# A change to a kernel

A Trainium2 kernel in raw Bass. Each change is traced through the code before it is run; then its result is given, and at the end why.

## The inputs

The reference program's inputs, by name, type and shape:

~~~text
x: float32 [2, 256, 256]
ctx_1024: float32 [2, 4096, 256]
mask_BxS2_bk0: bool [2, 4096]
mask_BxS2_ik0: int32 [2, 4096]
L0_xattn_Wq: float32 [256, 256]
L0_xattn_bq: float32 [256]
L0_xattn_Wk: float32 [256, 256]
L0_xattn_bk: float32 [256]
L0_xattn_Wv: float32 [256, 256]
L0_xattn_bv: float32 [256]
L0_xattn_Wo: float32 [256, 256]
L0_xattn_bo: float32 [256]
L0_attn_scale1: float32 [256]
L0_attn_scale2: float32 [256]
L0_attn_gamma: float32 [256]
L0_attn_qkv_w: float32 [768, 256]
L0_attn_proj_w: float32 [256, 256]
L0_attn_proj_b: float32 [256]
L0_attn_conv1_w: float32 [512, 256]
L0_attn_conv1_b: float32 [512]
L0_attn_conv2_w: float32 [256, 512]
L0_attn_conv2_b: float32 [256]
L0_ffn_w1_w: float32 [1024, 256]
L0_ffn_w1_s: float32 [1024]
L0_ffn_w2_w: float32 [1024, 256]
L0_ffn_w2_s: float32 [1024]
L0_ffn_h1_w: float32 [1024, 1024]
L0_ffn_h1_s: float32 [1024]
L0_ffn_h2_w: float32 [1024, 1024]
L0_ffn_h2_s: float32 [1024]
L0_ffn_w3_w: float32 [256, 1024]
L0_ffn_w3_s: float32 [256]
L1_xattn_Wq: float32 [256, 256]
L1_xattn_bq: float32 [256]
L1_xattn_Wk: float32 [256, 256]
L1_xattn_bk: float32 [256]
L1_xattn_Wv: float32 [256, 256]
L1_xattn_bv: float32 [256]
L1_attn_Wq: float32 [256, 256]
L1_attn_Wk: float32 [256, 256]
L1_attn_Wv: float32 [256, 256]
L1_attn_gamma: float32 [1]
L1_ffn_gate_w: float32 [8, 256]
L1_ffn_w_gate: float32 [8, 128, 256]
L1_ffn_w_up: float32 [8, 128, 256]
L1_ffn_w_down: float32 [8, 256, 128]
L2_xattn_Wq: float32 [256, 256]
L2_xattn_bq: float32 [256]
L2_xattn_Wk: float32 [256, 256]
L2_xattn_bk: float32 [256]
L2_xattn_Wv: float32 [256, 256]
L2_xattn_bv: float32 [256]
L2_attn_W_k: float32 [256, 256]
L2_attn_W_v: float32 [256, 256]
L2_attn_W_o: float32 [256, 256]
L2_ffn_router_w: float32 [256, 8]
L2_ffn_router_b: float32 [8]
L2_ffn_routed_w1: float32 [8, 256, 128]
L2_ffn_routed_w3: float32 [8, 256, 128]
L2_ffn_routed_w2: float32 [8, 128, 256]
L2_ffn_shared_w1: float32 [2, 256, 128]
L2_ffn_shared_w3: float32 [2, 256, 128]
L2_ffn_shared_w2: float32 [2, 128, 256]
L3_xattn_q_w: float32 [256, 256]
L3_xattn_q_b: float32 [256]
L3_xattn_k_w: float32 [256, 256]
L3_xattn_k_b: float32 [256]
L3_xattn_v_w: float32 [256, 256]
L3_xattn_v_b: float32 [256]
L3_attn_Wq: float32 [256, 256]
L3_attn_Wk: float32 [256, 256]
L3_attn_Wv: float32 [512, 256]
L3_attn_Wg: float32 [512, 256]
L3_attn_Wo: float32 [256, 512]
L3_attn_gnorm_w: float32 [128]
L3_ffn_wq: float32 [256, 256]
L3_ffn_bq: float32 [256]
L3_ffn_wk: float32 [256, 256]
L3_ffn_bk: float32 [256]
L3_ffn_wv: float32 [256, 256]
L3_ffn_bv: float32 [256]
L3_ffn_wo: float32 [256, 256]
L3_ffn_bo: float32 [256]
L3_ffn_ln1_g: float32 [256]
L3_ffn_ln1_b: float32 [256]
L3_ffn_ln2_g: float32 [256]
L3_ffn_ln2_b: float32 [256]
L3_ffn_wr: float32 [256, 8]
L3_ffn_w1: float32 [8, 256, 1024]
L3_ffn_b1: float32 [8, 1024]
L3_ffn_w2: float32 [8, 1024, 256]
L3_ffn_b2: float32 [8, 256]
~~~

## The kernel

This version passes the check below. Parts that the changes do not touch are left out, as marked.

~~~python
import itertools
from contextlib import ExitStack
import numpy as np
import concourse.bass as bass
from concourse import mybir
ALU = mybir.AluOpType
ACT = mybir.ActivationFunctionType
F32 = mybir.dt.float32
BF16 = mybir.dt.bfloat16
U8 = mybir.dt.uint8
I32 = mybir.dt.int32
F32R = mybir.dt.float32r
AX = mybir.AxisListType.X
T = 512
KEYS = 4096
# ... lines 16 to 50 left out
    def then_inc(self, *a):
        return self
# ... lines 53 to 57 left out
class Program:
# ... lines 59 to 61 left out
    def inc(self, what, *point, by=1):
        what = f"{self.name}_{what}"
        self.count[what] = self.count.get(what, 0) + by
        assert self.at.get(point, (what,))[0] == what, point
        self.latest = self.at[point] = (what, self.count[what])
        return self.semaphore(what), by
# ... lines 68 to 71 left out
    def lands(self, what, *point):
        return self.inc(what, *point, by=16)
    def end(self, stage):
        self.at["end", self.name, stage] = self.latest
    def wait_ge(self, *points):
        need = {}
        for p in points:
            if p is None:
                continue
            what, value = self.at.get(p, (None, 0))
            assert what or type(self.e) is Silent, p
            if value > max(self.seen.get(what, 0), need.get(what, 0)):
                need[what] = value
        for what, value in need.items():
            self.seen[what] = value
            self.e.wait_ge(self.semaphore(what), value)
    def wait_last(self):
        what, value = self.latest
# ... lines 90 to 110 left out
        before = [p for b in slot for p in self.banks.busy.get(b, ())]
# ... lines 112 to 126 left out
def perceiver(nc, pack, x_in, ctx_n, ctx_t, mask0, mask1, rows9, out):
    with ExitStack() as ctx:
# ... lines 129 to 131 left out
        def both(name, shape):
# ... lines 133 to 135 left out
        CT, CTr = both("CT", [128, 2, 8192])
        CN, CNr = both("CN", [128, 64, 256])
        X = sb("X", [128, 4, 256])
        H, Hr = both("H", [128, 4, 256])
        HT, HTr = both("HT", [128, 2, 512])
        CST = sb("CST", [128, SPAN["c"][1]])
        SM = sb("SM", [128, 1200])
        AR, ARr = both("AR", [128, 15640])
        CNf = CN[:].rearrange("p a b -> p (a b)")
        CNrf = CNr[:].rearrange("p a b -> p (a b)")
        CTf = CT[:].rearrange("p a b -> p (a b)")
# ... lines 147 to 154 left out
        def view(base, off, *shape):
            n = int(np.prod(shape))
            a = base[:, off:off + n]
            if len(shape) == 2:
                a = a.rearrange("p (a b) -> p a b", b=shape[1])
            if len(shape) == 3:
                a = a.rearrange("p (a b c) -> p a b c", b=shape[1], c=shape[2])
            if len(shape) == 4:
                a = a.rearrange("p (a b c d) -> p a b c d", b=shape[1], c=shape[2], d=shape[3])
            return a
# ... lines 165 to 214 left out
        def norm_dve(dv, s, src, dst, mv, rs, *points, name="h", scale=1.0, eps=1e-5):
# ... lines 216 to 220 left out
            for i in range(4):
                dv.wait_ge((name + "_rs", s))
                ve.tensor_scalar(dst[:, i, :], src[:, i, :], mv[:, i, 0:1], rs[:, i:i + 1], ALU.subtract,
# ... lines 224 to 239 left out
                ac.e.activation(junk[:, i, :], src[:, i, :], ACT.Square, accum_out=ss[:, i:i + 1]).then_inc(
                    *ac.inc("square", name + "_ss", s, i))
            ac.wait_ge((name + "_inv", s))
            ac.e.activation(rs, rs, ACT.Sqrt).then_inc(*ac.inc("root", name + "_rs", s))
        def rms_dve(dv, s, name, src, dst, ss, rs):
            ve = dv.e
            dv.wait_ge(*[(name + "_ss", s, i) for i in range(4)])
            ve.tensor_scalar(rs, ss, 1.0, 0.0, ALU.mult, ALU.add).then_inc(*dv.inc("norm", name + "_var", s))
            dv.wait_ge((name + "_var", s))
            ve.reciprocal(rs, rs).then_inc(*dv.inc("norm", name + "_inv", s))
            for i in range(4):
                dv.wait_ge((name + "_rs", s))
                ve.tensor_scalar(dst[:, i, :], src[:, i, :], rs[:, i:i + 1], None, ALU.mult).then_inc(
                    *dv.inc("norm", name, s, i))
        def turn_pe(pe, s, name, src, rows, gone):
            for i in range(4):
                b, before = PB.take((name, s, i), *gone(i))
                pe.wait_ge(*before, (rows, s, i), ("cst",))
                pe.e.transpose(PS[:, b, 0:128], src[:, i, 0:128], ident)
                pe.e.transpose(PS[:, b, 128:256], src[:, i, 128:256], ident).then_inc(
                    *pe.inc("turned", name + "_ps", s, i))
        def turn_out(pr, s, name, dst, which):
            for i in range(which, 4, 2):
                pr.wait_ge((name + "_ps", s, i))
                copy = pr.e.copy if which else pr.e.tensor_copy
                copy(dst[:, :, tok(i)], bank(name, s, i)[:, 0:256].rearrange("p (k t) -> p k t", k=2)).then_inc(
                    *pr.inc("turn", name, s, i))
        def turn_all(pe, s, name, src, rows):
            turn_pe(pe, s, name, src, rows, lambda i: [(name, s, i)])
        def add_row_pool(pl, s, row, *points):
            for i in range(4):
                pl.wait_ge(*points)
                pl.e.tensor_tensor(X[:, i, :], X[:, i, :], row, ALU.add).then_inc(*pl.inc("row", "row", s, i))
        def add_x_dve(dv, s, i, use, *points):
            dv.wait_ge(*points)
            dv.e.tensor_tensor(X[:, i, :], bank(*use)[:, 0:256], X[:, i, :], ALU.add).then_inc(*dv.inc("x", "x", s, i))
            x_done(dv, s, i, ("x", s, i))
        W9, w9_load = placed("s9", CNf, 9216)
# ... lines 278 to 283 stand in the diff
        Wq9, Wk9, Wv9 = mat(W9["Wq"], 2), mat(W9["Wk"], 2), mat(W9["Wv"], 2)
        kd9 = nc.dram_tensor("k_tiles", (2, 2, 128, 4, KEYS), F32, kind="Internal").ap()
        vd9 = nc.dram_tensor("v_ones", (128, 2, 16, 576), F32, kind="Internal").ap()
        md9 = nc.dram_tensor("mask_row", (2, KEYS), F32, kind="Internal").ap()
        KEY_JOBS = [(b, m, c) for b in range(2) for m in range(2) for c in range(8)]
        JOBS = {}
        upto = {"k": 0, "v": 0}
        for place, kinds in (("b1", "kvkv"), ("t1", "k"), ("s1a", "vv"), ("s1b", "vv"), ("s1c", "v"), ("h1", "v"),
                             ("t1b", "k"), ("b2", "kv"), ("t2", "k"), ("s2", "v"), ("b3", "kk"), ("t3", "k"),
                             ("h3", "v"), ("b4", "kv"), ("t4", "k"), ("b5", "kvk"), ("t5", "v"), ("h5", "v"),
                             ("b6", "kkkk"), ("t6", "k"), ("h6", "v"), ("b7", "kvk"), ("t7", "v"),
                             ("s7", "v"), ("b8", "kvkv"), ("t8", "k"), ("r8", "v"), ("b9", "vvk"),
                             ("t9", "k"), ("s9", "kvkvvv"), ("heads", "kvkvkvkvk")):
            JOBS[place] = []
            for kind in kinds:
                JOBS[place].append((kind, upto[kind]))
                upto[kind] += 1
        assert upto == {"k": 32, "v": 32}, upto
        START_V = [n for kind, n in JOBS["s9"] if kind == "v"]
        V_SLOT = [START_V.index(n) % 4 if n in START_V else n % 2 for n in range(32)]
        V_BEFORE = [max([m for m in range(n) if V_SLOT[m] == V_SLOT[n]], default=None) for n in range(32)]
        def job_halves(kind, n):
            if kind == "k":
                b2, m, c = KEY_JOBS[n]
                s0 = b2 * KEYS + c * 512
                return [(slice(0, 512), [(Wk9[:, kt, tok(m)], CT[:, kt, s0:s0 + 512])], kt == 0, kt == 1)
                        for kt in range(2)]
            return [(slice(y * 256, y * 256 + 256), [(CT[:, kt, (2 * n + y) * 128:(2 * n + y) * 128 + 128], Wv9[:, kt, :])
                                                     for kt in range(2)], True, True) for y in range(2)]
        def job_half_pe(pe, ring, kind, n, half):
            cols, pairs, first, final = job_halves(kind, n)[half]
            if half == 0:
                b, before = ring.take(("job", kind, n), ("job", kind, n))
                pe.wait_ge(*before, ("w", 9))
            z = mm(pe.e, bank("job", kind, n)[:, cols], pairs, first, final)
            if half:
                z.then_inc(*pe.inc("keys", "job_ps", kind, n))
        def job_pe(pe, ring, kind, n):
            for half in range(2):
                job_half_pe(pe, ring, kind, n, half)
        def jobs_pe(pe, place):
            for kind, n in JOBS.get(place, ()):
                job_pe(pe, PB, kind, n)
        def job_act(ac, kind, n):
            ps = bank("job", kind, n)
            if kind == "k":
                m = KEY_JOBS[n][1]
                ac.wait_ge(("job_ps", kind, n), ("stored", kind, n - 4) if n > 3 else None)
                ac.e.activation(KR9[n % 4], ps, ACT.Identity, bias=W9["bk"][:, m:m + 1]).then_inc(
                    *ac.inc("keys", "job", kind, n))
            else:
                slot, gone = V_SLOT[n], V_BEFORE[n]
                v = VS9[slot].rearrange("p (y c) -> p y c", y=2)[:, :, 0:272].rearrange("p y (h r) -> p y h r", r=17)
                ac.wait_ge(("job_ps", kind, n), ("v_ones", slot) if gone is None else ("stored", kind, gone))
                ac.e.copy(v[:, :, :, 0:16], ps.rearrange("p (y h r) -> p y h r", y=2, r=16)).then_inc(
                    *ac.inc("keys", "job", kind, n))
        def half_pe(pe, place, y):
            n = JOBS[place][0][1]
            b, before = PB.take(("half", n, y), ("job", "v", n) if y else ("half", n))
            pe.wait_ge(*before, ("w", 9))
            mm(pe.e, PS[:, b, 0:256], [(CT[:, kt, (2 * n + y) * 128:(2 * n + y) * 128 + 128], Wv9[:, kt, :])
                                       for kt in range(2)]).then_inc(
                *(pe.inc("keys", "job_ps", "v", n) if y else pe.inc("keys", "half_ps", n)))
        def half_act(ac, place, y):
            n = JOBS[place][0][1]
            v = VS9[V_SLOT[n]].rearrange("p (y c) -> p y c", y=2)[:, y, 0:272].rearrange("p (h r) -> p h r", r=17)
            ac.wait_ge(("job_ps", "v", n) if y else ("half_ps", n), ("stored", "v", V_BEFORE[n]))
            ac.e.copy(v[:, :, 0:16], bank("half", n, y)[:, 0:256].rearrange("p (h r) -> p h r", r=16)).then_inc(
                *(ac.inc("keys", "job", "v", n) if y else ac.inc("keys", "half", n)))
        def jobs_act(ac, jobs):
            for kind, n in jobs:
                job_act(ac, kind, n)
        def job_pool(pl, kind, n):
            if kind == "v":
                return
            ge, r, head = pl.e, KR9[n % 4], KH9[n % 2]
            pl.wait_ge(("job", kind, n), ("stored", kind, n - 2) if n > 1 else None)
# ... lines 361 to 367 stand in the diff
                pl.e.memset(v[:, :, 0:272].rearrange("p y (h r) -> p y h r", r=17)[:, :, :, 16], 1.0).then_inc(
                    *pl.inc("fill", "v_ones_h", k))
                pl.wait_last()
                pl.e.memset(v[:, :, 272:288], 1.0).then_inc(*pl.inc("fill", "v_ones", k))
                pl.wait_last()
        def jobs_pool(pl, place, *points):
            for kind, n in JOBS[place]:
                if kind == "k":
                    pl.wait_ge(*points)
                job_pool(pl, kind, n)
        def job_sp(sp, kind, n):
            if kind == "k":
                b2, m, c = KEY_JOBS[n]
                sp.wait_ge(("k_rest", 9, n))
                to = kd9[b2, m, :, :, c * 512:c * 512 + 512]
                head = KH9[n % 2].bitcast(F32).unsqueeze(1).to_broadcast([128, 3, 512])
                sp.e.dma_start(to[:, 0:3, :], head).then_inc(*sp.lands(f"k_out{n % 2}", "stored", kind, n))
                sp.e.dma_start(to[:, 3, :], KR9[n % 4]).then_inc(*sp.lands(f"k_out{n % 2}", "stored", kind, n))
            else:
                sp.wait_ge(("job", kind, n))
                sp.e.dma_start(vd9[:, n // 16, n % 16, :], VS9[V_SLOT[n]]).then_inc(
                    *sp.lands(f"v_out{V_SLOT[n]}", "stored", kind, n))
        def jobs_sp(sp, *places, kinds="vk"):
            for k in kinds:
                for place in places:
                    for kind, n in JOBS[place]:
                        if kind == k:
                            job_sp(sp, kind, n)
        def begin_pe(pe, s):
            jobs_pe(pe, f"b{s}")
            after(pe, s)
        def begin_act(ac, s, rs, name="h"):
            jobs_act(ac, JOBS[f"b{s}"][:1])
            after(ac, s)
            norm_act(ac, s, rs, name)
            jobs_act(ac, JOBS[f"b{s}"][1:])
        OB = H
        W0, w0_load = placed("s0", AR, 13312)
        M_AT = 11367
        MB = view(CNf, M_AT, 2048).bitcast(BF16)
        MW = [view(CNf, M_AT + 2048 + 1024 * k, 1024).bitcast(I32) for k in range(2)]
        MU = [w.bitcast(U8) for w in MW]
        SC, TR, MR = banks.ring((0, 1), (2, 3)), banks.ring((4,), (5,)), banks.ring((6,), (7,))
        OR = banks.ring((0,), (1,), (2,), (3,))
        def tile_of(g):
            return 2 * (g // 8) + g % 2
        def part_of(g):
            return g % 8 // 2
        def chunk_of(g, h):
            return 8 * (g // 8) + 2 * part_of(g) + h
        def last_use(k):
            return 8 * (k // 8) + 2 * (k % 8 // 2) + 1, k % 2
        def xattn(s, W, scale, places, masked):
            sm_begin()
            rs_n, st, mv = sm(4), sm(4, 6), sm(4, 2)
            Wq, Wk, Wv = (mat(W[k], 2) for k in ("Wq", "Wk", "Wv"))
            w_at, ct_at, pt_at, p_at, cn_at = places
            CTH, CTR = ([view(ARr, ct_at + 2048 * k + o, 2, 512) for k in range(3)] for o in (0, 1024))
# ... lines 426 to 429 left out
            CNH = [view(a, o, 4, 256) for a, o in ((CNrf, 8192), (ARr, cn_at), (ARr, cn_at + 1024))]
# ... lines 431 to 552 left out
            def rest_of_context(pr, k, *pieces):
                pr.wait_ge(("cth", s, k))
                for kt, c in pieces or [(slice(0, 2), slice(0, 512))]:
                    z = pr.e.tensor_tensor(CTR[k % 3][:, kt, c], context_t(k)[:, kt, c], CTHf[k % 3][:, kt, c],
                                           ALU.subtract)
                z.then_inc(*pr.inc("rest", "ctr", s, k))
            def dve_part(dv):
# ... lines 560 to 579 left out
                for m in range(2):
                    dv.wait_ge(("qnh", s, m))
                    ve.tensor_tensor(QNR[:, m, :], bank("q2", s, m), QNHf[:, m, :], ALU.subtract).then_inc(
# ... lines 583 to 634 left out
                def rest_of_weights(g, h):
                    u = 2 * g + h
                    dv.wait_ge(("pth", s, g, h))
                    ve.tensor_tensor(PTR[u % 3], bank("pt", s, g, h), PTHf[u % 3], ALU.subtract).then_inc(
# ... lines 639 to 681 left out
            def act_part(ac):
                ae = ac.e
                def split_t(k):
                    ac.wait_ge(("ct", k // 2), ("s_ps", s, *last_use(k - 3)) if k > 2 else None)
                    ae.copy(CTH[k % 3], context_t(k)).then_inc(*ac.inc("head", "cth", s, k))
                def split_n(k):
                    ac.wait_ge(("cn", s, k // 8, k % 8 // 2), ("mix", s, *last_use(k - 3)) if k > 2 else None)
                    ae.copy(CNH[k % 3], context_n(k, CN)).then_inc(*ac.inc("head", "cnh", s, k))
# ... lines 690 to 760 left out
            def pool_part(pl):
                def split_n(k):
                    pl.wait_ge(("cnh", s, k))
                    for y in range(4):
                        z = pl.e.tensor_tensor(context_n(k, CNr)[:, y, :], context_n(k, CN)[:, y, :], CNHf[k % 3][:, y, :],
                                               ALU.subtract)
# ... lines 767 to 789 left out
        def load_context(sp, s, b):
            for q in range(4):
                if s or b:
                    sp.wait_ge(("mix", s, 2 * q + 1, 1) if b else ("hp_ps", 1, 7) if s == 3 else ("mix", s - 3, 9 + 2 * q, 1))
                sp.e.dma_start(CN[:, q * 8:q * 8 + 8, :], ctx_n[:, b * 32 + q * 8:b * 32 + q * 8 + 8, :]).then_inc(
                    *sp.lands(f"cn{q}", "cn", s, b, q))
        def sync_0(sp):
            se = sp.e
            se.dma_start(*cst_load).then_inc(*sp.lands("cst", "cst"))
            se.dma_start(X[:], x_in.rearrange("b (i p) d -> p (b i) d", p=128)).then_inc(*sp.lands("x_in", "x_in"))
            se.dma_start(*w0_load).then_inc(*sp.lands("w0", "w", 0))
            for b in range(2):
                se.dma_start(MW[b], mask0[b:b + 1, :].partition_broadcast(128)).then_inc(*sp.lands(f"mu{b}", "mu", b))
                for q in range(4 * b, 4 * b + 4):
                    se.dma_start(CT[:, :, q * 1024:q * 1024 + 1024], ctx_t[:, :, q * 1024:q * 1024 + 1024]).then_inc(
                        *sp.lands(f"ct{q}", "ct", q))
                if b == 0:
                    load_context(sp, 0, 0)
            se.dma_start(*w9_load).then_inc(*sp.lands("w9", "w", 9))
            se.dma_start(MI9.rearrange("p (b t) -> p b t", b=2), mask1.rearrange("b (p t) -> p b t", p=128)).then_inc(
                *sp.lands("mask1", "mask1"))
            load_context(sp, 0, 1)
            sp.wait_ge(("s_ps", 0, 15, 1))
            se.dma_start(*qkv_load).then_inc(*sp.lands("w1", "w", 1))
            se.dma_start(*s1_load).then_inc(*sp.lands("w1b", "wb", 1))
            for q in range(2):
                at = SPAN["s2"][0] + 2048 * q
                sp.wait_ge(("mix", 0, 9 + 2 * q, 1))
                se.dma_start(CNf[:, 2048 * q:2048 * q + 2048], pack[:, at:at + 2048]).then_inc(*sp.lands(f"w12_{q}", "w12", q))
        def sync_1(sp):
            sp.wait_ge(("mask_row",))
            sp.e.dma_start(md9.rearrange("b (p t) -> p b t", p=128), MB9.bitcast(F32).rearrange("p (b t) -> p b t", b=2)).then_inc(
                *sp.lands("mask_out", "mask_out"))
# ... lines 823 to 841 left out
        def pe_1(pe):
# ... lines 843 to 857 left out
            for b2, m in bm:
                b, before = PB.take(("km", 1, b2, m), ("km", 1, b2, m), ("ksum", 1, b2, m))
# ... lines 860 to 864 left out
            for b2, m in bm:
                q = QF1[:, m, b2 * 256:b2 * 256 + 256]
                b, before = PB.take(("at", 1, b2, m), ("at", 1, b2, m))
                pe.wait_ge(*before, ("km", 1, b2, m), ("ks", 1, b2, m), ("q", 1, 0), ("q", 1, 1))
# ... lines 869 to 895 left out
        def dve_1(dv):
# ... lines 897 to 910 left out
            for b2, m in bm:
                ps = bank("km", 1, b2, m)
                c = ksum[:, 2 * b2 + m:2 * b2 + m + 1]
                dv.wait_ge(("km_ps", 1, b2, m))
                ve.tensor_tensor(KM1[:, b2, m, :], ps[:, 0:128], W1["bd16"], ALU.mult).then_inc(
                    *dv.inc("mixed", "km", 1, b2, m))
# ... lines 917 to 976 left out
        def pool_1(pl):
            ge = pl.e
            weights_pool_1(pl)
            pl.wait_ge(*w1)
            ge.tensor_tensor(W1["pb"], W1["pb"], W1["gamma"], ALU.mult).then_inc(*pl.inc("row", "pbg", 1))
            ge.tensor_tensor(W1["c2b"], W1["c2b"], W1["gamma"], ALU.mult).then_inc(*pl.inc("row", "c2g", 1))
            for i in range(4):
                pl.wait_ge(("h", 1, i), ("pbg", 1))
                ge.tensor_tensor(HB1[:, i, :], H[:, i, :], W1["pb"], ALU.add).then_inc(*pl.inc("row", "hb", 1, i))
            jobs_pool(pl, "b1", *[("zt", 1, i, 1) for i in range(4)])
            jobs_pool(pl, "t1")
            for i in range(4):
                pl.wait_ge(("yh", 1, i), *[("z2", 1, j) for j in range(4)])
                ge.tensor_tensor(Y1[:, i, :], Y1[:, i, :], X[:, i, :], ALU.add).then_inc(*pl.inc("row", "xy", 1, i))
            for i in range(4):
                pl.wait_ge(("xy", 1, i), ("c2g", 1))
                ge.tensor_tensor(Y1[:, i, :], Y1[:, i, :], W1["c2b"], ALU.add).then_inc(*pl.inc("row", "xyb", 1, i))
# ... lines 994 to 1001 left out
        W12R = [view(CNrf, 2048 * k, 2, 1024) for k in range(2)]
        W12H = [view(CNrf, 4096 + 2048 * k, 2, 1024) for k in range(2)]
        HF2 = [view(a, 0, 8, 512) for a in (AR, CNf, AR)]
        HR2 = [view(a, 0, 8, 512) for a in (ARr, CNrf, ARr)]
        HH2 = [view(a, 4096, 8, 512) for a in (ARr, CNrf, ARr)]
# ... lines 1007 to 1009 left out
        HTH2, HTR2 = view(CNrf, 8192, 2, 512), HTr
        W3F = [Hf, HT[:].rearrange("p a b -> p (a b)")]
        W3R = [Hrf, HTr[:].rearrange("p a b -> p (a b)")]
        W3H = [CNrf[:, 8192:9216], ARr[:, 14336:15360]]
# ... lines 1014 to 1019 left out
        def turn_rest_dve(dv, s, head, dst):
            for i in range(4):
                dv.wait_ge(("hth", s, i))
                dv.e.tensor_tensor(dst[:, :, tok(i)], bank("ht", s, i)[:, 0:256].rearrange("p (k t) -> p k t", k=2),
                                   head[:, :, tok(i)].bitcast(F32), ALU.subtract).then_inc(*dv.inc("turn", "ht", s, i))
# ... lines 1025 to 1060 left out
        def dve_2(dv):
# ... lines 1062 to 1065 left out
            def rest_of_hidden(l, m):
                dv.wait_ge(("hh", l, m))
                ve.tensor_tensor(HR2[l][:, m, :], HF2[l][:, m, :], HH2[l][:, m, :].bitcast(F32), ALU.subtract).then_inc(
                    *dv.inc("rest", "hr", l, m))
            def rest_of_layer(n):
                dv.wait_ge(("hwh", n))
                ve.tensor_tensor(HWR[n % 3], HWF[n % 3], HWH[n % 3].bitcast(F32), ALU.subtract).then_inc(
# ... lines 1073 to 1095 left out
        def act_2(ac):
# ... lines 1097 to 1101 left out
            def head_of_layer(n):
                ac.wait_ge(("hw", n), ("hp_ps", (n - 3) // 8, (n - 3) % 8) if n > 2 else None)
                ae.copy(HWH[n % 3], HWF[n % 3]).then_inc(*ac.inc("head", "hwh", n))
# ... lines 1105 to 1128 left out
        def weights_pool_1(pl):
            pl.wait_ge(("mix", 0, 15, 1))
            for k in range(8):
                raw, c = CNf[:, 512 * k:512 * k + 512], slice(512 * k, 512 * k + 512)
                head = CNrf[:, 4096 + 512 * k:4608 + 512 * k]
                pl.wait_ge(("w12", k // 4))
                pl.e.tensor_copy(head, raw).then_inc(*pl.inc("split", "w12h", k))
                pl.wait_ge(("w12h", k))
                pl.e.tensor_tensor(CNrf[:, c], raw, head.bitcast(F32), ALU.subtract).then_inc(
                    *pl.inc("split", "w12r", k))
        def weights_pool_2(pl):
            for j in range(2):
                for k in range(2):
                    c = slice(512 * k, 512 * k + 512)
                    pl.wait_ge(("w3", 2, j), ("u_ps", 2, 7))
                    pl.e.tensor_copy(W3H[j][:, c], W3F[j][:, c]).then_inc(*pl.inc("split", "w3h", j, k))
                    pl.wait_ge(("w3h", j, k))
                    z = pl.e.tensor_tensor(W3R[j][:, c], W3F[j][:, c], W3H[j][:, c].bitcast(F32), ALU.subtract)
                    z.then_inc(*(pl.inc("split", "w3r", j) if k else pl.inc("split", "w3r_half", j)))
# ... lines 1148 to 1153 left out
        def sync_2(sp):
# ... lines 1155 to 1157 left out
            se.dma_start(SC2, pack[:, s0 + 6144:s0 + SPAN["s2"][1]]).then_inc(*sp.lands("w2s", "w2s", 2))
            def layer(n):
# ... lines 1160 to 1162 left out
                se.dma_start(HWF[n % 3], pack[:, at:at + 1024]).then_inc(*sp.lands(f"hw{n % 3}", "hw", n))
# ... lines 1164 to 1166 left out
            se.dma_start(W3F[0], pack[:, s0 + 4096:s0 + 5120]).then_inc(*sp.lands("w23_0", "w3", 2, 0))
            jobs_sp(sp, "b2", "t2")
            sp.wait_ge(("u_ps", 2, 7))
            se.dma_start(W3F[1], pack[:, s0 + 5120:s0 + 6144]).then_inc(*sp.lands("w23_1", "w3", 2, 1))
# ... lines 1171 to 1175 left out
            se.dma_start(*w3_load).then_inc(*sp.lands("w3", "w", 3))
# ... lines 1177 to 1179 left out
        def sync_3(sp):
# ... lines 1181 to 1184 left out
            sp.e.dma_start(*w4_load).then_inc(*sp.lands("w4", "w", 4))
# ... lines 1186 to 1278 left out
        def sync_4(sp):
            after(sp, 4)
            sp.e.dma_start(*w5_load).then_inc(*sp.lands("w5", "w", 5))
# ... lines 1282 to 1329 left out
        def experts(s, W, WR, n, n_gated, R, RT, work, gate_first, HTH, HTR, GUH, DH):
# ... lines 1331 to 1397 left out
            def rows_rest_dve(dv):
                dv.wait_ge(("hth", s))
                for kt in range(2):
                    z = dv.e.tensor_tensor(HTR[kt], HT[:, kt, :], HTH[:, kt, :].bitcast(F32), ALU.subtract)
                z.then_inc(*dv.inc("rest", "htr", s))
            def dve_part(dv):
# ... lines 1404 to 1408 left out
                for e in range(n):
# ... lines 1410 to 1427 left out
                    if e < n - 1:
                        dv.wait_ge(("hh", s, e))
                        ve.tensor_tensor(HBR[e % 3], h, HBH[e % 2].bitcast(F32), ALU.subtract).then_inc(
# ... lines 1431 to 1437 left out
            def rows_head_act(ac):
                ac.wait_ge(*ht_all(s))
                ac.e.copy(HTH, HT[:]).then_inc(*ac.inc("head", "hth", s))
            def head_gate_up(ac, e):
                if e < n:
                    ac.wait_ge(late(e), ("u_ps", s, e - 2) if e > 2 else None)
                    ac.e.copy(GUH[e % 2][:, 0:256], W[f"g{e}"])
                    ac.e.copy(GUH[e % 2][:, 256:512], W[f"u{e}"]).then_inc(*ac.inc("head", "guh", s, e))
            def head_down(ac, e):
                if e < n - 1:
                    ac.wait_ge(late(e), ("down", s, e - 3) if e > 2 else None)
                    ac.e.copy(DH[e % 3], W[f"d{e}"]).then_inc(*ac.inc("head", "dh", s, e))
            def act_part(ac):
# ... lines 1451 to 1456 left out
                for e in range(n):
# ... lines 1458 to 1470 left out
                    if e < n - 1:
                        ac.wait_ge(ready(e), ("down", s, e - 2) if e > 1 else None)
                        ae.copy(HBH[e % 2], HB[e % 3]).then_inc(*ac.inc("head", "hh", s, e))
                if gate_first:
                    half_act(ac, f"h{s}", 1)
            def rest_gate_up(dv, e):
                if e < n:
                    dv.wait_ge(("guh", s, e))
                    for k, kind in enumerate("gu"):
                        z = dv.e.tensor_tensor(WR[f"{kind}{e}"], W[f"{kind}{e}"],
                                               GUH[e % 2][:, 256 * k:256 * k + 256].bitcast(F32), ALU.subtract)
                    z.then_inc(*dv.inc("rest", "gur", s, e))
            def rest_down(dv, e):
                if e < n - 1:
                    dv.wait_ge(("dh", s, e))
                    dv.e.tensor_tensor(WR[f"d{e}"], W[f"d{e}"], DH[e % 3].bitcast(F32), ALU.subtract).then_inc(
# ... lines 1487 to 1496 left out
        pe_experts_5, dve_experts_5, act_experts_5, rows_rest_5, rows_head_5 = experts(
            5, W5, WR5, 8, 8, R5, RT5, 2322, True, view(CNrf, 8192, 2, 512),
# ... lines 1499 to 1509 left out
        def dve_5(dv):
# ... lines 1511 to 1528 left out
            ve.tensor_tensor(rest5, rw5, parts5[:, :, 0], ALU.subtract).then_inc(*dv.inc("route", "rw_rest", 5))
            ve.tensor_tensor(parts5[:, :, 1], rw5, parts5[:, :, 0], ALU.subtract).then_inc(*dv.inc("route", "rw_p1", 5))
# ... lines 1531 to 1533 left out
            ve.tensor_tensor(parts5[:, :, 2], rest5, parts5[:, :, 1], ALU.subtract).then_inc(
# ... lines 1535 to 1556 left out
        def sync_5(sp):
            after(sp, 5)
            sp.e.dma_start(*w6_load).then_inc(*sp.lands("w6", "w", 6))
# ... lines 1560 to 1563 left out
        def sync_6(sp):
# ... lines 1565 to 1568 left out
            sp.e.dma_start(*w7_load).then_inc(*sp.lands("w7", "w", 7))
# ... lines 1570 to 1589 left out
        def attention(s, QP, KP, VP, CTX, PT, RC, dsel, scale, ready, out, extra=(None, None), free=None,
# ... lines 1591 to 1593 left out
            def pe_score(pe, u):
# ... lines 1595 to 1603 left out
                z.then_inc(*pe.inc("attend", "st_ps", s, u))
# ... lines 1605 to 1641 left out
            def act_part(ac):
                for what, u in attention_steps():
                    b2, g, cols = of_unit(u)
                    if what == "score":
                        for y in range(2):
                            b = banks.of("st", s, u, y)[0]
                            ac.wait_ge(("st_ps", s, u), ("mix", s, u - R) if u >= R else None)
# ... lines 1649 to 1773 left out
        def sync_7(sp):
            se = sp.e
            after(sp, 7)
            se.dma_start(*w8_load).then_inc(*sp.lands("w8", "w", 8))
# ... lines 1778 to 1802 left out
        def dve_8(dv):
# ... lines 1804 to 1816 left out
            ve.tensor_tensor(ex8, top8b, top8, ALU.subtract).then_inc(*dv.inc("route", "under", 8))
# ... lines 1818 to 1834 left out
            ve.tensor_tensor(rest8, w8, parts8[:, :, 0, :], ALU.subtract).then_inc(*dv.inc("route", "w_rest", 8))
            ve.tensor_tensor(parts8[:, :, 1, :], w8, parts8[:, :, 0, :], ALU.subtract).then_inc(
                *dv.inc("route", "w_p1", 8))
            dv.wait_ge(("w_rest", 8), ("w_p1", 8))
            ve.tensor_tensor(parts8[:, :, 2, :], rest8, parts8[:, :, 1, :], ALU.subtract).then_inc(
                *dv.inc("route", "w_p2", 8))
            dv.wait_ge(("w_p2", 8), ("oh2", 8))
            for n, oh in enumerate((oh8, oh8b)):
                ve.tensor_tensor(R8[:, :, 24 * n:24 * n + 24].rearrange("p a (k e) -> p a k e", k=3),
                                 oh.unsqueeze(2).to_broadcast([128, 4, 3, 8]),
                                 parts8[:, n].rearrange("p k a -> p a k").unsqueeze(3).to_broadcast([128, 4, 3, 8]),
                                 ALU.mult).then_inc(*dv.inc("route", "R", 8))
            dve_experts_8(dv)
            dv.end(8)
        def act_8(ac):
            begin_act(ac, 8, s8_rs)
            warm(ac, ACT.Exp)
            turn_out(ac, 8, "ht", HT, 1)
            rows_head_8(ac)
            jobs_act(ac, JOBS["t8"])
            ac.wait_ge(("under", 8))
            ac.e.activation(ex8, ex8, ACT.Exp).then_inc(*ac.inc("route", "ex", 8))
            warm(ac, ACT.Silu)
            jobs_act(ac, JOBS["r8"])
            act_experts_8(ac)
            end_act(ac, 8)
        VP9 = view(CNf, 0, 32, 288)
        def pool_8(pl):
            jobs_pool(pl, "b8", ("R", 8))
            jobs_pool(pl, "t8")
            pl.end(8)
        def sync_8(sp):
            after(sp, 8)
            sp.e.dma_start(*w8_late).then_inc(*sp.lands("w8b", "late", 8))
            jobs_sp(sp, "b8", "t8", "r8")
            fixed_rows(sp, 0)
            for i in range(2):
                fetch(sp, i, ("job_ps", "k", 15), ("job_ps", "v", 15))
            for q in range(4):
                sp.wait_ge(*[("stored", "v", n) for n in range(16)])
                sp.e.dma_start(CNf[:, 2304 * q:2304 * q + 2304], vd9[:, 0, 4 * q:4 * q + 4, :]).then_inc(
                    *sp.lands(f"v_in{q}", "v_in", 0, q))
        sm_begin()
        s9_rs = sm(4)
        MX9, ri9 = sm(2, 2, 2, 4), sm(2, 2, 2)
# ... lines 1880 to 1886 stand in the diff
        RT9 = [view(AR, o + 512 * k, 512) for k in range(2)]
        CX9 = [view(AR, o + 1024 + 256 * k, 256) for k in range(2)]
        o += 1536
        MM9 = view(AR, o, 2, 2, 128)
        PT9 = [view(a, 0, 4, 256) for a in (Hf, HT[:].rearrange("p a b -> p (a b)"), AR[:, 12288:13312],
                                            AR[:, o + 512:o + 1536], CTf[:, 10240:11264], CTf[:, 11264:12288])]
        SEL9 = mat(W9["select"], 2)
        AHEAD = 10
        def of_pair(p):
            return p // 8, p % 8, slice((p // 8) * 256, (p // 8) * 256 + 256)
        jobs, PAIR_JOBS = list(JOBS["heads"]), {}
        for p in range(5):
            PAIR_JOBS[8 * p + 1] = jobs.pop(0)
            if jobs:
                PAIR_JOBS[8 * p + 5] = jobs.pop(0)
        assert not jobs
        def start_steps():
            jobs = list(JOBS["s9"])
            for u in range(2 * AHEAD):
                if u == 0:
                    yield "select", 0, 0
                    yield ("job", *jobs.pop(0))
                yield "best", u // 2, u % 2
                if u == 8:
                    yield "select", 1, 0
                if u % 2 and jobs:
                    yield ("job", *jobs.pop(0))
                if u == 15:
                    yield "best_rows", 0, 0
                if u == 17:
                    yield "turn_rows", 0, 0
            assert not jobs
        def pair_steps():
            for g in range(128):
                p, k = g // 8, g % 8
                if g + AHEAD < 128:
                    yield "beside", g, 0
# ... lines 1924 to 1927 left out
                    yield "beside", g, 1
                    if g:
                        yield "mix", 2 * g - 1, 0
                else:
                    yield "both", g, 0
                    yield "both", g, 1
# ... lines 1934 to 1949 left out
        def pe_9(pe):
            te = pe.e
            begin_pe(pe, 9)
            def best_bank(g, e):
                b, before = BP9.take(("best", 9, g, e), ("best", 9, g, e))
                pe.wait_ge(*before, ("km", g // 2), ("qm", g // 8 % 8))
                return b
            def best(g, e, b, y):
                b2, pr, _ = of_pair(g // 8)
                c = 2 * (g % 8 // 2) + y
                return te.matmul(PS[:, b + y, :], QQ9[ROWS9[e], pr, tok(2 * b2 + g % 2)],
                                 KB9[g // 8 % 3][ROWS9[e], c * 512:c * 512 + 512], start=True, stop=True,
# ... lines 1962 to 1966 left out
            def score(p, s, e, b, z):
                _, pr, cols = of_pair(p)
                c = 2 * s + z
                return te.matmul(PS[:, b, z * 256:z * 256 + 256], KB9[p % 3][ROWS9[e], c * 128:c * 128 + 128],
                                 QQ9[ROWS9[e], pr, cols], start=True, stop=True, skip_group_check=True)
            def best_beside(g, e, p, s):
                b = best_bank(g, e)
                for y in range(2):
# ... lines 1975 to 1977 left out
                    score(p, s + y, 1 - e, bs, 1).then_inc(*pe.inc("score", "st_ps", 9, p, s + y, 1 - e))
                last.then_inc(*pe.inc("best", "best_ps", 9, g, e))
            def both(p, s):
# ... lines 1981 to 1986 left out
                a.then_inc(*pe.inc("score", "st_ps", 9, p, s, 0))
                b.then_inc(*pe.inc("score", "st_ps", 9, p, s, 1))
# ... lines 1989 to 1993 left out
            def select(n):
# ... lines 1995 to 2001 left out
                z.then_inc(*pe.inc("proj", "sel_ps", n))
# ... lines 2003 to 2024 left out
            for what, n, k in pair_steps():
                if what == "beside":
                    best_beside(n + AHEAD, k, n // 8, 2 * (n % 8))
                if what == "both":
                    both(n // 8, 2 * (n % 8) + k)
# ... lines 2030 to 2050 left out
        def dve_9(dv):
# ... lines 2052 to 2062 left out
            def best_rows(p):
                a = p % 2
                to = MM9[:, a].rearrange("p i (e c) -> p e i c", e=2)
                dv.wait_ge(("best", 9, 8 * p + 7, 0), ("best", 9, 8 * p + 7, 1), ("mm", 9),
                           ("row_ps", 9, p - 2) if p > 1 else None)
                ve.tensor_reduce(to[:, :, :, 32], MX9[:, a], AX, ALU.max).then_inc(*dv.inc("best", "mxs", 9, p))
# ... lines 2069 to 2075 left out
            for m in range(2):
                dv.wait_ge(("q_ps", 9, m))
                ve.tensor_scalar(RT9[m], bank("q", 9, m), W9["bq"][:, m:m + 1], 0.25, ALU.add, ALU.mult).then_inc(
                    *dv.inc("split", "q_scaled", m))
                dv.wait_ge(("q_head", m))
                ve.tensor_tensor(QP9[:, 1, m, :], RT9[m], QP9[:, 0, m, :].bitcast(F32), ALU.subtract).then_inc(
                    *dv.inc("split", "q_rest", m))
            for what, n, k in itertools.chain(start_steps(), pair_steps()):
                if what == "best":
                    best(n, k)
                if what == "beside":
# ... lines 2087 to 2105 left out
        def act_9(ac):
# ... lines 2107 to 2111 left out
            for m in range(2):
                ac.wait_ge(("q_scaled", m), ("job_ps", "k", 15), ("job_ps", "v", 15))
                ae.copy(QP9[:, 0, m, :], RT9[m]).then_inc(*ac.inc("split", "q_head", m))
            def exp(p, s, e):
                i = 16 * p + s
                ac.wait_ge(("st_ps", 9, p, s, e), ("mix", 9, (i - 6) // 16, (i - 6) % 16) if i > 5 else None)
                if i == 3:
                    ac.wait_ge(*[("stored", "v", max(m for m in START_V if V_SLOT[m] == slot)) for slot in (2, 3)])
                ae.activation(PT9[i % 6][:, 2 * e:2 * e + 2, :],
                              bank("st", 9, p, s, e).rearrange("p (c q) -> p c q", c=2), ACT.Exp).then_inc(
                    *ac.inc("exp", "e", 9, p, s, e))
            def exp_both(p, s):
                i, b = 16 * p + s, banks.of("st", 9, p, s, 2)[0]
                ac.wait_ge(("st_ps", 9, p, s, 0), ("st_ps", 9, p, s, 1), ("mix", 9, (i - 6) // 16, (i - 6) % 16))
                ae.activation(PT9[i % 6], PS[:, b:b + 2, :].rearrange("p e (c q) -> p (e c) q", c=2), ACT.Exp).then_inc(
                    *ac.marks("exp", [("e", 9, p, s, e) for e in range(2)]))
            for what, n, k in start_steps():
                if what == "job":
                    job_act(ac, n, k)
                if what == "select":
                    for pr in range(4 * n, 4 * n + 4):
                        ac.wait_ge(("sel_ps", n))
                        ae.activation(QQ9[:, pr, :], bank("sel", pr), ACT.Identity, bias=W9["ones2"]).then_inc(*ac.inc("proj", "qm", pr))
            for what, n, k in pair_steps():
                if what == "beside":
                    exp(n // 8, 2 * (n % 8), 1 - k)
                    exp(n // 8, 2 * (n % 8) + 1, 1 - k)
                if what == "both":
                    exp_both(n // 8, 2 * (n % 8) + k)
                if what == "job":
                    job_act(ac, n, k)
                if what == "mix" and n % 16 == 15:
                    p = n // 16
                    ac.wait_ge(("mix", 9, p, 15), ("fin_ps", 9, p - 2) if p > 1 else None)
                    ae.copy(CX9[p % 2], PS[:, 7, 0:256]).then_inc(*ac.inc("mixed", "cx", 9, p))
            end_act(ac, 9)
        def pool_9(pl):
            after(pl, 9)
            values_ones(pl, (2, 3))
# ... lines 2151 to 2165 stand in the diff
                    b2, pr, _ = of_pair(n)
                    x = X[:, 2 * b2:2 * b2 + 2, 32 * pr:32 * pr + 32]
                    pl.wait_ge(("fin_out", 9, n), ("fin", 9, n - 1) if n else ("row", 9, 3))
                    pl.e.tensor_tensor(x, x, t9[n % 2].rearrange("p i e r -> p i (e r)"), ALU.add).then_inc(
                        *pl.inc("mixed", "fin", 9, n))
            pl.end(9)
        W10, w10_load = placed("s10", CTf, 4096, None, "Wo")
        W10b, w10_more = placed("s10", CTf, 12288, "Wo")
        W10.update(W10b)
        W10_PIECES = [(to[:, c:min(c + 1024, to.shape[1])], src[:, c:min(c + 1024, to.shape[1])])
                      for to, src in (w10_load, w10_more) for c in range(0, to.shape[1], 1024)]
        W10_AT = {81 + 2 * i: piece for i, piece in enumerate(W10_PIECES)}
        def fixed_rows(sp, b2):
            rows = kd9[b2].rearrange("m (h d) s t -> (m h) d s t", d=16)
            sp.wait_ge(("mask_out",), *[("stored", "k", 16 * b2 + c) for c in range(16)])
            for d, row in ((0, md9[b2:b2 + 1, :]), (8, rows9)):
                sp.e.dma_start(rows[:, d, 0, :], row.to_broadcast([16, KEYS])).then_inc(
                    *sp.lands("fixed_rows", "fixed_rows", b2))
        def fetch(sp, i, *points):
# ... lines 2185 to 2203 stand in the diff
            jobs_sp(sp, "b9", kinds="v")
            fetch(sp, 2)
            fetch(sp, 3)
            jobs_sp(sp, "b9", "t9", kinds="k")
            for n, job in enumerate(JOBS["s9"]):
                job_sp(sp, *job)
                if n < 5:
                    fetch(sp, 4 + n)
            for what, n, k in pair_steps():
                if what == "beside" and n == 37 and k == 0:
                    fixed_rows(sp, 1)
                if what in ("beside", "both") and n % 2 == 0 and n and k == 0 and n // 2 + 8 < 64:
                    fetch(sp, n // 2 + 8)
                if what == "job":
                    job_sp(sp, n, k)
                if what == "mix" and n // 16 == 7:
                    i = n % 16
                    sp.wait_ge(("mix", 9, 7, i), *[("stored", "v", j) for j in range(16, 32)])
                    se.dma_start(CNf[:, 576 * i:576 * i + 576], vd9[:, 1, i, :]).then_inc(
                        *sp.lands(f"v_in{i // 4}", "v_in", 1, i // 4))
                if what == "beside" and k == 0 and n in W10_AT:
                    sp.wait_ge(("job_ps", "k", 31), ("job_ps", "v", 31), ("st_ps", 9, n // 8, 2 * (n % 8) - 1, 0))
                    se.dma_start(*W10_AT[n]).then_inc(*sp.lands("w10", "w", 10))
        sm_begin()
        s10_rs = sm(4)
        ss10, rr10 = sm(4, 4), sm(4, 4)
        RQ, RK = view(CNf, 0, 2, 512), view(CNf, 1024, 2, 512)
        VV, GG10, OO = view(CNf, 2048, 4, 512), view(CNf, 4096, 4, 512), view(CNf, 6144, 4, 512)
        AT10, OT10 = view(CNf, 8192, 8, 512), view(CNf, 12288, 4, 512)
        tA, tB = view(CNf, 14336, 512), view(CNf, 14848, 512)
        cos, sin = (W10[k].unsqueeze(1).to_broadcast([128, 2, 256]) for k in ("cos", "sin"))
        dec10 = W10["decay"].rearrange("p (j h t) -> p j h t", j=2, h=4)
        turned10 = [("Wq", "Wqs", RQ, 0.125, 0), ("Wq", "Wqs", RQ, 0.125, 1), ("Wk", "Wks", RK, 1.0, 0),
                    ("Wk", "Wks", RK, 1.0, 1)]
        bh = [(b, h) for b in range(2) for h in range(4)]
        def two(a):
            return a.rearrange("p (b t) -> p b t", b=2)
# ... lines 2241 to 2383 left out
        ER = [view(CTf, 0, 4096), view(CTf, 8192, 4096), view(AR, 11100, 4096), view(CTf, 4096, 4096)]
        def load_expert(sp, e, *points):
            s0 = SPAN["s11e"][0] + e * 4096
            sp.wait_ge(*points)
            sp.e.dma_start(ER[e % 4], pack[:, s0:s0 + 4096]).then_inc(*sp.lands(f"expert{e % 4}", "ew", e))
        def sync_10(sp):
            after(sp, 10)
            sp.e.dma_start(*w11_load).then_inc(*sp.lands("w11", "w", 11))
# ... lines 2392 to 2430 left out
        D11 = [view(CNrf, 9472 + 1024 * k, 4, 256) for k in range(2)]
        H11H, H11R = view(CNrf, 11520, 4, 256), view(CNrf, 12544, 4, 256)
# ... lines 2433 to 2581 left out
        def dve_11(dv):
# ... lines 2583 to 2598 left out
            for i in range(4):
                dv.wait_ge(("h_rs", 11))
                ve.tensor_scalar(H[:, i, :], X[:, i, :], xmv[:, i, 0:1], r2[:, i:i + 1], ALU.subtract, ALU.mult).then_inc(
# ... lines 2602 to 2607 left out
            for i in range(4):
                dv.wait_ge(("x1_rs", 11))
                ve.tensor_scalar(X1[:, i, :], X[:, i, :], xmv[:, i, 0:1], r1[:, i:i + 1], ALU.subtract, ALU.mult).then_inc(
# ... lines 2611 to 2616 left out
            for k, u in enumerate(UNITS11):
                to = MM11[:, k % 2].rearrange("p i (j r) -> p j i r", r=32)[:, :, :, 16]
                for y in range(2):
                    b = banks.of("best", 11, u, y)[0]
                    dv.wait_ge(("best_ps", 11, u), ("row_ps", 11, UNITS11[k - 2]) if k > 1 else ("mm", 11))
                    ve.tensor_reduce(to[:, 2 * y:2 * y + 2, :],
# ... lines 2623 to 2666 left out
            ve.tensor_tensor(pr11, lg11, up8(mxl11), ALU.subtract).then_inc(*dv.inc("route", "under", 11))
# ... lines 2668 to 2686 left out
            for what, e in expert_steps():
# ... lines 2688 to 2694 left out
                if what == "weights":
# ... lines 2696 to 2711 left out
                    ve.tensor_tensor(GP11[:, :, :, 1], GG11, GP11[:, :, :, 0], ALU.subtract).then_inc(
                        *dv.inc("route", "gp1", 11))
                    ve.tensor_tensor(rest11, GG11, GP11[:, :, :, 0], ALU.subtract).then_inc(
                        *dv.inc("route", "gp_rest", 11))
                    dv.wait_ge(("gp1", 11), ("gp_rest", 11))
                    ve.tensor_tensor(GP11[:, :, :, 2], rest11, GP11[:, :, :, 1], ALU.subtract).then_inc(
# ... lines 2718 to 2726 left out
                if what == "result":
# ... lines 2728 to 2732 left out
                    if e < 7:
                        dv.wait_ge(("y2", e), ("yp", e, 0))
                        ve.tensor_tensor(YB11[p], YG11[p], YP11[p][:, 0, :], ALU.subtract).then_inc(
                            *dv.inc("expert", "y_rest", e))
                        ve.tensor_tensor(YP11[p][:, 1, :], YG11[p], YP11[p][:, 0, :], ALU.subtract).then_inc(
                            *dv.inc("expert", "yp", e, 1))
                        dv.wait_ge(("y_rest", e), ("yp", e, 1))
                        ve.tensor_tensor(YP11[p][:, 2, :], YB11[p], YP11[p][:, 1, :], ALU.subtract).then_inc(
# ... lines 2741 to 2804 left out
        def pool_11(pl):
            ge = pl.e
# ... lines 2807 to 2809 left out
            ge.memset(MM11, 0.0).then_inc(*pl.inc("fill", "mm", 11))
            pl.wait_last()
            ge.tensor_copy(TRIU11, CS["triu"]).then_inc(*pl.inc("fill", "counts", 11))
            pl.wait_last()
            ge.tensor_copy(ONES11, CS["ones"]).then_inc(*pl.inc("fill", "counts", 11))
            for i in range(4):
                pl.wait_ge(*[("x1", 11, k) for k in range(4)], *h_all(11), ("w", 11), ("mq", 11, 7))
                ge.tensor_tensor(X1[:, i, :], X1[:, i, :], W11["bo"], ALU.add).then_inc(*pl.inc("row", "x1b", i))
            for i in range(4):
                pl.wait_ge(("h11", "11b", i), ("y_ps", 11, 3))
                ge.tensor_copy(H11H[:, i, :], H[:, i, :]).then_inc(*pl.inc("split", "h11h", i))
            for i in range(4):
                pl.wait_ge(("h11h", i))
                ge.tensor_tensor(H11R[:, i, :], H[:, i, :], H11H[:, i, :].bitcast(F32), ALU.subtract).then_inc(
                    *pl.inc("split", "h11r", i))
            for i in range(4):
                pl.wait_ge(("x2", i))
                ge.tensor_tensor(X[:, i, :], X[:, i, :], X2[:, i, :], ALU.add).then_inc(*pl.inc("row", "x_x2", i))
# ... lines 2828 to 2891 left out
        def sync_program(sp):
# ... lines 2893 to 2905 left out
            for q in range(2):
                sp.wait_ge(("x", 11, q))
                sp.e.dma_start(rows[:, 2 * q:2 * q + 2, :], X[:, 2 * q:2 * q + 2, :]).then_inc(*sp.lands("out", "out", q))
# ... lines 2909 to 2918 left out
            sync_program(Program("sp", eng, semaphore, at))
# ... lines 2920 to 3044 left out
    b2 = _row(a[L + "b2"].reshape(-1))
# ... lines 3046 to 3085 left out
~~~

## The check

Each version is built for the chip and then run in the instruction-level simulator with its race detector on. The run must end, and the outputs must be finite and agree with the reference within bounds. A version can fail by a data race, a semaphore race, a deadlock, NaN or inf, wrong values, a read of memory that it has not written, or a refusal by the build. The simulator fills memory that was never written with NaN and refuses most reads of bytes that still belong to an earlier tile.

## Change 1, to the kernel above

~~~diff
--- before.py
+++ after.py
@@ -278,6 +278,7 @@
         o = 9216 + SPAN["s9"][1]
         KR9 = [view(CNf, o + 512 * k, 512) for k in range(4)]
         KH9 = [view(CNrf, o + 2048 + 512 * k, 512) for k in range(2)]
+        KX9 = [view(CNrf, o + 512 * k, 512) for k in range(4)]
         VS9f = CNf[:, o + 3584:o + 4736]
         VS9 = [VS9f[:, 576 * k:576 * k + 576] for k in range(2)] + [AR[:, 14336 + 576 * k:14912 + 576 * k] for k in range(2)]
         MI9, MB9 = view(CNf, o + 4736, 64).bitcast(I32), CNrf[:, o + 4800:o + 4864]
@@ -361,7 +362,7 @@
             pl.wait_last()
             ge.tensor_copy(head, r).then_inc(*pl.inc("split", "k_head", 9, n))
             pl.wait_last()
-            ge.tensor_tensor(r, r, head.bitcast(F32), ALU.subtract).then_inc(*pl.inc("split", "k_rest", 9, n))
+            ge.tensor_tensor(KX9[n % 4], r, head.bitcast(F32), ALU.subtract).then_inc(*pl.inc("split", "k_rest", 9, n))
         def values_ones(pl, slots):
             for k in slots:
                 v = VS9[k].rearrange("p (y c) -> p y c", y=2)
@@ -1880,7 +1881,6 @@
         t9 = [sm(2, 2, 16) for _ in range(2)]
         QQ9 = view(ARr, 0, 8, 512)
         KB9 = [a[:, off:off + 4096] for a, off in ((CTrf, 0), (ARr, 4096), (ARr, 8192))]
-        ST9 = [CTf[:, 8192 + 1024 * k:9216 + 1024 * k] for k in range(2)]
         ROWS9 = [slice(64 * e, 64 * e + 64) for e in range(2)]
         QP9 = view(ARr, 8192, 2, 2, 512)
         o = 12288
@@ -2151,15 +2151,9 @@
             add_row_pool(pl, 9, W9["bv"], *h_all(9))
             jobs_pool(pl, "b9")
             jobs_pool(pl, "t9")
-            for i in range(4):
-                keys_pool(pl, i)
             for n, job in enumerate(JOBS["s9"]):
                 job_pool(pl, *job)
-                if n < 5:
-                    keys_pool(pl, 4 + n)
             for what, n, k in pair_steps():
-                if what in ("beside", "both") and n % 2 == 0 and n and k == 0 and n // 2 + 8 < 64:
-                    keys_pool(pl, n // 2 + 8)
                 if what == "job":
                     job_pool(pl, n, k)
                 if what == "finish":
@@ -2185,19 +2179,16 @@
             p, q = i // 4, i % 4
             b2, pr, _ = of_pair(p)
             a = 32 * (pr % 4)
+            if p == 0:
+                sp.wait_ge(("job_ps", "k", 15), ("job_ps", "v", 15))
+            if p == 2:
+                sp.wait_ge(("sel_ps", 1))
+            if p > 2:
+                sp.wait_ge(*[("st_ps", 9, p - 3, 4 * q + 3, e) for e in range(2)])
             sp.wait_ge(("km", i - 2) if i > 1 else None, ("fixed_rows", b2), *points)
-            sp.e.dma_start(ST9[i % 2], kd9[b2, pr // 4, a:a + 32, :, 1024 * q:1024 * q + 1024].rearrange(
-                "r s t -> (r s) t")).then_inc(*sp.lands(f"km{i % 2}", "staged", i))
-        def keys_pool(pl, i):
-            p, q = i // 4, i % 4
-            if p == 0:
-                pl.wait_ge(("job_ps", "k", 15), ("job_ps", "v", 15))
-            if p == 2:
-                pl.wait_ge(("sel_ps", 1))
-            if p > 2:
-                pl.wait_ge(*[("st_ps", 9, p - 3, 4 * q + 3, e) for e in range(2)])
-            pl.wait_ge(("staged", i))
-            pl.e.tensor_copy(KB9[p % 3][:, 1024 * q:1024 * q + 1024], ST9[i % 2]).then_inc(*pl.inc("keys", "km", i))
+            sp.e.dma_start(KB9[p % 3][:, 1024 * q:1024 * q + 1024].bitcast(F32),
+                           kd9[b2, pr // 4, a:a + 32, :, 1024 * q:1024 * q + 1024].rearrange("r s t -> (r s) t")).then_inc(
+                *sp.lands(f"km{i % 2}", "km", i))
         def sync_9(sp):
             se = sp.e
             after(sp, 9)
~~~

### Trace

1. The diff, hunk by hunk.
 - Hunk 1 adds `KX9`, four 512-column views of `CNrf` at `o + 512 * k`, the offsets of `KR9`.
 - Hunk 2 makes Pool's k_rest subtraction write `KX9[n % 4]` instead of `r`.
 - Hunk 3 drops `ST9` (CTf 8192 to 10239).
 - Hunk 4 drops `keys_pool` calls from `pool_9`: 0 to 3, 4 to 8, and 9 to 63.
 - Hunk 5 makes `fetch` write `KB9[p % 3]` directly by DMA, moves the three reuse waits onto SP, and turns point `("km", i)` into a DMA landing on semaphores `km0`/`km1`.

2. `KX9`. Does the aliased view break the subtraction or the store? `r` is `KR9[n % 4]` in `CNf`, and the output is the same columns of `CNrf`, from the pair `CN, CNr = both(...)`. `CNrf` and `CNf` are used as one storage elsewhere: `MB9` lies in `CNrf` right after the `CNf` view `MI9`, and `W9` and `KR9` share one running offset `o` with `KH9`. The subtraction was already in place, element on element, so only the output dtype changes. Pool already writes a float32r subtraction in `weights_pool_1`, whose output is `CNrf[:, c]`. Its inputs stay F32, in SBUF. The store `sp.e.dma_start(to[:, 3, :], KR9[n % 4])` waits `("k_rest", 9, n)`, so it reads the rounded remainder. Reuse of the slot by ACT waits `("stored", kind, n - 4)`, unchanged. Closed.

3. Values. The removed `tensor_copy` into a float32r view rounded the keys. What rounds them now? Slots 0 to 2 come from `KH9`, a float32r view written by `ge.tensor_copy(head, r)`. Slot 3 is now rounded by hunk 2. Row d=0 comes from `MB9`, in `CNrf`, so it is a float32r buffer. Row d=8 comes from the input `rows9`, whose contents are left out; if it needed rounding, it no longer gets it. That cannot be settled in print, but a constant row is the natural reading. The double conversion of already rounded values changed nothing before, and the remainder is rounded once as before.

4. Operand legality of the DMA. The destination is `.bitcast(F32)` and the source `kd9` is F32. The Trainium skill's DMA page says a cast needs the Pool queue and that a float32r destination always casts; with the bitcast there is no cast, so SP is allowed. Shapes: 32 rows × 4 parts = 128 partitions by 1024 columns, the same as the old `ST9` slice. Does the build demand that a float32r matmul operand be written in that dtype? The Trainium skill does not say, and no printed matmul shows a DMA-written float32r operand. This remains a risk, not a finding.

5. First fetches. `fetch(sp, 0)` and 1 run in `sync_8`, and write `KB9[0]` = CTrf 0 to 2047. Who still reads there? CT with kt=0 and tokens 0 to 4095 belongs to batch 0: k jobs 0 to 15 (`s0 = b2*KEYS + c*512`) and v jobs 0 to 15 (the last ends at 31·128+128 = 4096). The new wait is `("job_ps", "k", 15), ("job_ps", "v", 15)`. The skill's TensorE page says matmuls complete in program order, so these cover the earlier jobs. Batch 1 jobs read kt=0 from column 4096 on, outside `KB9[0]`. Closed for i = 0 to 3.

6. p == 1, i = 4 to 7, `KB9[1]` = ARr 4096 to 8191. There is no p == 1 branch, as in the old `keys_pool`. Could stage 8 data in AR still be in use? These fetches are in `sync_9`, behind `after(sp, 9)`; the Pool copies were behind `after(pl, 9)`. The body of `after` is left out. Besides that, `fetch(sp, 4)` follows `job_sp` of the first s9 job, a k job that waits `("k_rest", 9, n)`; Pool produces it after `add_row_pool(... *h_all(9))`. SP thus runs no earlier than Pool did. Stage 9's own AR views printed here, among them `QQ9` 0 to 4095, `QP9` 8192 to 10239 and `RT9` from 12288, miss the range.

7. p == 2, i = 8 to 11, `KB9[2]` = ARr 8192 to 12287 over `QP9`. The wait is `("sel_ps", 1)`, the second selection, after PE has read `QP9`. Can SP stall for ever there? `fetch(8)` follows s9 job 4. In `start_steps`, job 4 is at u=7, best(4,0) at u=8, then select 1, then job 5 at u=9. PE before select 1 needs best up to g=4, i.e. `("km", 2)`, which is already fetched. ACT does job 4 before select 1 and needs no later SP store for it. SP resumes. Best at u=19 has g=9 and needs km 4. No cycle.

8. p > 2. Middle trip n=32: i=24, p=6, q=0; the wait is `st_ps` (3, 3, e), scored at step g=25. In general n = 8P+2q waits for step n-7, and PE at that step does best n+3, needing km (n+3)//2, far below n//2+8. For i=12 (n=8) the wait is st_ps (0, 3), of step 1. The last is n=110, i=63, p=15, q=3, waiting st_ps (12, 15) of step 103. Score columns for q are s = 4q to 4q+3, 256 each, so s = 4q+3 with both e is the last reader; best reads of that piece precede it on PE. Write-after-read is closed.

9. Read-after-write. PE waits `("km", g // 2)` in `best_bank`; g//2 = 4p+q names the 1024-column piece that `c = 2*(g%8//2)+y` reads. Best runs ten g ahead of the score, so every score read lies behind that wait. The point is now a landing of 16, so all data has landed.

10. Semaphores. Can two DMAs share `km0` in flight? Fetch i waits `("km", i - 2)` first, and i-2 is on the same semaphore, so full counts 16, 32, ... are reached one DMA at a time. The skill's warning on a shared semaphore needs two in flight; here that is excluded. PE's ≥ wait for an earlier value stays met by later ones. `fixed_rows` still gates the DRAM reads: i ≥ 32 first occurs at n=48, after `fixed_rows(sp, 1)` at n=37.

11. Other SP waits. W10 at n=81 waits for step 80's score; PE there needs km 45, and SP has issued 48. The removed Pool work leaves job and finish order intact. `ST9` has no other printed use, and W10 and `PT9` are unchanged.

12. Weighing. The riskiest access is the direct DMA into `KB9[p % 3]`, closed by the `st_ps` waits for p − 3 and by `("km", g // 2)`. No race, semaphore fault or cycle shows. What is left is a possible build rule on float32r producers, and the unseen `rows9`. The forecast is a pass.

Verdict before the run: it passes the check (chance of passing: 66 in 100).

### Result

The version read memory that it had not written, or went out of bounds.

~~~text
RuntimeError: Attempt to read data for sbuf tensor CN (id: 8) accessed memory that's potentially conflicting with
  - CNr (line 130, 
~~~

## Trying a fix

The message, cut after `CNr (line 130,`, says that a read through CN met bytes that now belong to CNr. For key job n, ACT writes `KR9[n % 4]`, a view of `CNf`, and Pool reads it there. The changed subtraction then writes `KX9[n % 4]`, the same columns through `CNrf`, so the bytes pass to CNr. After `("k_rest", 9, n)`, `job_sp` still stores slot 3 from `KR9[n % 4]`, a read through CN. The changed output view set this off; the semaphore order is right. The repair must read the remainder through its writer's tensor, as F32 so that SP's DMA does not cast. Writing `r` again would lose the rounding. `KH9` and `MB9` are already stored through `bitcast(F32)`; no other printed reader takes the remainder through `KR9`.

~~~diff
--- before.py
+++ after.py
@@ -384,5 +384,5 @@
                 head = KH9[n % 2].bitcast(F32).unsqueeze(1).to_broadcast([128, 3, 512])
                 sp.e.dma_start(to[:, 0:3, :], head).then_inc(*sp.lands(f"k_out{n % 2}", "stored", kind, n))
-                sp.e.dma_start(to[:, 3, :], KR9[n % 4]).then_inc(*sp.lands(f"k_out{n % 2}", "stored", kind, n))
+                sp.e.dma_start(to[:, 3, :], KX9[n % 4].bitcast(F32)).then_inc(*sp.lands(f"k_out{n % 2}", "stored", kind, n))
             else:
                 sp.wait_ge(("job", kind, n))
~~~

The store now names CNr, the tensor that wrote the remainder, with the same bytes, shape and F32 type, and its wait on `k_rest` is unchanged. ACT's next write through `KR9` still waits for `stored`, and hands the bytes back to CN before Pool reads them. No space or count changes. The remaining risk is a fault hidden until now in the direct DMA into `KB9`, in ownership or in the reuse waits; the printed waits cover it, so a pass is likelier. Chance of passing: 82 in 100.

The patched version passed the check.

The pass confirms that the slot-3 store was the read refused, and no second fault shows in the check. The patched version was not run on a chip. By the code, the store has the same address, size, type and wait under either name, so the patch only corrects the declared owner and quiets the check. It gives up neither overlap nor any part of the change, and no other printed place needs mending.

## Why change 1 failed

The rule comes from the check: for most reads, bytes last written under one tensor are not to be read under another, even where both name the same storage. Before the change the subtraction wrote back to `r`, so writer and reader of the remainder were both `CN`.

Only the checker objects: by the code, a chip would move the same data under either name (not run).

The trace in hindsight. Step 2 went wrong. It asked whether the aliased view breaks the store, and closed on address and order: "so it reads the rounded remainder". It assumed that the checker follows bytes and not the tensor that last wrote them. The stated check refuses most reads of bytes that still belong to an earlier tile.

The printed code showed the convention. Beside the two stores that the first try names, Pool reads `head.bitcast(F32)`: each reads float32r bytes through the float32r name. Of the stores in `job_sp` that read what Pool wrote in float32r, only the slot-3 store kept the old one.

Step 2's remark that "only the output dtype changes" is false as well: the owning tensor changes too. Step 12 follows from step 2: it calls the DMA into `KB9` the riskiest access, and its list of what is left omits the slot-3 store, which failed. Step 4's open build risk and step 3's doubt about `rows9` did not fail the check: the patched version keeps the direct DMA into `KB9` and passes. Steps 8 to 10, which decide the reuse and the landing of `KB9`, hold.

To carry over. When a change redirects a write to an aliased tensor, whether of another dtype or the same, list every later reader of those bytes and check that each reads through the tensor that wrote last, with a bitcast where the type must stay.
